# A change to a kernel

A Trainium2 kernel in raw Bass. Each change is traced through the code before it is run; then its result is given, and at the end why.

## The inputs

From the reference program:

~~~python
kernel_name = 'mk_conv_preact_d4_conv_nchw16_r4_77368a'
~~~

The reference program's inputs, by name, type and shape:

~~~text
x: float32 [8, 16, 128, 128]
L0_conv_w_experts: float32 [3, 16, 16, 3, 3]
L0_conv_bias: float32 [16]
L0_conv_fc_w: float32 [3, 16]
L0_conv_fc_b: float32 [3]
L1_conv_weight: float32 [16, 1, 3, 3]
L3_conv_w1: float32 [64, 128]
L3_conv_w2: float32 [64, 64]
L3_conv_w3: float32 [64, 64]
L3_conv_w4: float32 [64, 64]
L3_conv_w5: float32 [64, 64]
~~~

## The kernel

This version passes the check below. Parts that the changes do not touch are left out, as marked.

~~~python
from contextlib import ExitStack
import numpy as np
import concourse.bass as bass
from concourse import mybir
F32 = mybir.dt.float32
F32R = mybir.dt.float32r
ALU = mybir.AluOpType
ACT = mybir.ActivationFunctionType
AX = mybir.AxisListType
B, C, H, W = 8, 16, 128, 128
R = 8
K = H // R
P = R * C
N = K * W
Q = 4
KB = K // Q
CH = KB * W
EXPERTS = 3
HID = 64
M = P // 32
BOX = 17
# ... lines 22 to 57 stand in the diff
        for name, m in parts:
            m = np.asarray(m, np.float32)
            m = m.reshape(m.shape[0], -1)
            CONSTS[name] = (n, at, m.shape[1])
            cols.append(m)
            at += m.shape[1]
        tables.append(np.concatenate(cols, axis=1))
    return tables
def build(nc, x, w_experts, conv_bias, fc_w, fc_b, w_depth, w1, w2, w3, w4, w5, con_early, con_channel, con_late, out):
    with ExitStack() as ctx:
        def sb(name, shape, dtype=F32):
            return ctx.enter_context(nc.sbuf_tensor(name, shape, dtype))
        def pb(name, shape):
            return ctx.enter_context(nc.psum_tensor(name, shape, F32))
        def sem(name):
            return ctx.enter_context(nc.semaphore(name))
        def const(name, rows=None):
            table, at, n = CONSTS[name]
            return tables[table][0:rows or tables[table].shape[0], at:at + n]
        xs = sb("xs", [P, B * N])
# ... lines 78 to 86 stand in the diff
        near_part = [sb(f"near_part{n}", [P, K + 2, W], F32R) for n in range(2)]
        box_mat = sb("box_mat", [P, 3, P], F32R)
        near_mat = sb("near_mat", [P, 3, P], F32R)
        near = sb("near", [P, N])
        near_rest = sb("near_rest", [P, CH], F32R)
        stack = [sb(f"stack{n}", [P, CH], F32R) for n in range(2)]
# ... lines 93 to 97 left out
        NAT = (M + 3) * P
        CHANNEL = con_channel.shape[1]
        LATE = con_late.shape[1]
        wc_in = u_flat[0:C, NAT + CHANNEL:NAT + CHANNEL + EXPERTS * C * 9].rearrange("c (n t) -> c n t", t=9)
        w1raw = g_flat[:, LATE:LATE + P]
        w5raw = g_flat[0:HID, LATE + P:LATE + 2 * P].rearrange("p (a b) -> p a b", b=HID)
        w1eff = g_flat[:, LATE + 2 * P:LATE + 2 * P + C]
        small = g_flat[:, LATE + 2 * P + C:]
        wd_in, bias_in, fcb_in = small[0:C, 0:9], small[0:C, 9:10], small[0:1, 10:10 + EXPERTS]
# ... lines 107 to 122 stand in the diff
        w1T = [sb(f"w1T{n}", [P, M, P], F32R) for n in range(2)]
# ... lines 124 to 133 stand in the diff
        nmax = sb("nmax", [P, 1])
        ex = sb("ex", [P, EXPERTS + 1])
        route = sb("route", [P, EXPERTS])
        pz = pb("pz", [P, M, CH])
        pc = pb("pc", [P, 2, CH])
        po = pb("po", [P, CH])
        psm = pb("psm", [P, 512])
# ... lines 141 to 145 left out
        zeroed = sem("zeroed")
        setup_dve = sem("setup_dve")
        setup_pe = sem("setup_pe")
# ... lines 149 to 151 left out
        norm_step = [sem(f"norm_step{k}") for k in range(4)]
        y0_written = sem("y0_written")
        y1_written = sem("y1_written")
        y2_written = sem("y2_written")
        y3_written = sem("y3_written")
# ... lines 157 to 159 left out
        near_pairs_done = sem("near_pairs_done")
        near_rows = sem("near_rows")
        near_high = sem("near_high")
        near_low = sem("near_low")
# ... lines 164 to 171 stand in the diff
        logits_mm = sem("logits_mm")
        route_exp = sem("route_exp")
        mix_step = sem("mix_step")
        spread_step = sem("spread_step")
# ... lines 176 to 190 left out
        def blocks(t, j):
            return t[:, j * KB:(j + 1) * KB, :]
        def own_rows(t, c):
            return t[:, 1 + c * KB:1 + (c + 1) * KB, :]
        def box_chunk(c):
            return box_sum[:, c % 2, :].rearrange("p (k w) -> p k w", w=PITCH)[:, :, RAD:RAD + W]
        SPLIT = 2
        STACK = 3 * 16
# ... lines 199 to 208 stand in the diff
        def clips(j, q):
            return (1, 3) if isinstance(j, int) and (j == B - 1 or j == B - 2 and q == 0) else ()
        def carried(j, q):
            return isinstance(j, int) and j == B - 1 and q < Q - 1
        def steps(j, q, l, m, counted):
            n = sum(LAYERS * len(counted(i, p)) for i in range(j + 1) for p in range(Q) if (i, p) < (j, q))
            c = counted(j, q)
            return n + l * len(c) + c.index(m) + 1
        def clip_n(j, q, l, m):
            return steps(j, q, l, m, clips)
        def relu_n(j, q, l, m):
            if not isinstance(j, int):
                return zn(j, q, l, m)
            return steps(j, q, l, m, lambda i, p: [a for a in range(M) if a not in clips(i, p)])
        def apart(j, q):
            return isinstance(j, int) and (j, q) >= (B - 3, Q - 1)
        def elus(j, q, l):
# ... lines 226 to 231 stand in the diff
            if p:
                return t - 1, p - 1
            return None if isinstance(t, int) and t == 1 else (t - 2, Q - 1)
        def norm_at(p, conv, mlp):
            return 1 if p > 1 and conv and not mlp else 0
        NEXT = {0: 1, 1: 2, 2: 3}
        def work(t, p, early, late):
            k, i = LAYER[p], t + AHEAD[p]
            return (k, i) if (early if AHEAD[p] else late) else None
        def before(t, p, early, late):
            if p == 0:
                return None if isinstance(t, int) and t < 0 else (1, 0) if isinstance(t, int) and t == 0 else (3, t - 1)
            for q in range(p - 1, -1, -1):
                if work(t, q, early, late):
                    return work(t, q, early, late)
            return (3, t - 1)
        def rounds(eng, one):
# ... lines 249 to 251 left out
            with eng.Fori(2, B - 2) as t:
                one(t, True, True, True, True)
            one(B - 2, True, True, True, False)
            one(B - 1, False, True, True, False)
            one(B, False, False, True, False)
        def spread(eng, i):
            eng.wait_ge(mix_step, i * MIX + MIX)
# ... lines 259 to 277 stand in the diff
            def load(i):
# ... lines 279 to 300 stand in the diff
                             xs[:, bass.ds(j * N, N)].rearrange("p (k w) -> p k w", w=W)).then_inc(out_stored, 16)
            def stack_rests(j, q):
                sp.wait_ge(near_split, SPLIT * (Q * j + q + 1))
                top, bottom = slice(0, HID), slice(HID, P)
                def move(n, to, source, rows):
                    sp.dma_start(stack[n][to, :].bitcast(F32), source[rows, :].bitcast(F32)).then_inc(stack_in, 16)
                move(1, bottom, stack[0], bottom)
                move(1, top, near_rest, bottom)
                sp.wait_ge(stack_in, STACK * (Q * j + q) + 32)
                move(0, bottom, near_rest, top)
            def one(t, early, late, mlp, more):
                if mlp:
                    stack_rests(t - 1, 1)
                    if not (isinstance(t, int) and t == 1):
# ... lines 315 to 325 stand in the diff
                    for i in range(2 + 3 * (t + 1), 5 + 3 * (t + 1)):
# ... lines 327 to 334 stand in the diff
            store(B - 1)
            sp.wait_ge(out_stored, B * LOAD)
        @block.gpsimd
# ... lines 338 to 361 stand in the diff
            def split_near(j, q):
                if q > 0:
                    pool.wait_ge(z_mm, zn(j, q - 1, 0, M - 1))
                elif not (isinstance(j, int) and j == 0):
                    pool.wait_ge(z_mm, zn(j - 1, Q - 1, 0, M - 1))
                pool.wait_ge(conv_evac[3], Q * j + q + 1)
                part = near[:, q * CH:(q + 1) * CH]
                pool.tensor_tensor(stack[0][:, :], part, const("ones")[:, 0:1].to_broadcast([P, CH]), ALU.mult).then_inc(near_split, 1)
                pool.wait_ge(near_split, SPLIT * (Q * j + q) + 1)
                pool.tensor_tensor(near_rest[:, :], part, stack[0][:, :], ALU.subtract).then_inc(near_split, 1)
            def one(t, early, late, mlp, more):
# ... lines 373 to 380 left out
                if early:
                    scales(t + 1, 1)
                if late:
                    lower_box(t, 3)
                if mlp:
                    split_near(t - 1, 2)
                if late:
                    scales(t, 3)
# ... lines 389 to 396 stand in the diff
                    scales(t + 1, 2)
                if late:
                    split_near(t, 0)
# ... lines 400 to 402 left out
        def _(act):
            act.dma_start(tables[1], con_channel).then_inc(s_channel, 16)
            with nc.allow_non_contiguous_dma(reason="small weights, once"):
                act.dma_start(wc_in[:, :, :], w_experts.rearrange("n o c a b -> c (n o) (a b)")).then_inc(s_channel, 16)
                act.dma_start(wd_in[:, :], w_depth.rearrange("c z a b -> c (z a b)")).then_inc(s_channel, 16)
                act.dma_start(bias_in[:, :], conv_bias.rearrange("(c z) -> c z", z=1)).then_inc(s_channel, 16)
                act.dma_start(fcT[:, :], fc_w.rearrange("n c -> c n")).then_inc(s_channel, 16)
            act.dma_start(fcb_in[:, :], fc_b.rearrange("(z n) -> z n", z=1)).then_inc(s_channel, 16)
            for p in range(2):
                act.dma_start(w1raw[p * HID:(p + 1) * HID, :], w1).then_inc(s_weights, 16)
                act.dma_start(w5raw[:, p, :], w5).then_inc(s_weights, 16)
            act.wait_ge(zeroed, 1)
            for p in range(2):
                for l, w in enumerate((w2, w3, w4)):
                    act.dma_start(wnat[p * HID:(p + 1) * HID, M + l, p * HID:(p + 1) * HID], w).then_inc(s_weights, 16)
            def normal0(i):
                act.wait_ge(norm_step[0], i * NORM + NORM)
                act.activation(y0[:, :, 1:W + 1], sample(i).rearrange("p (k w) -> p k w", w=W), ACT.Identity,
                               bias=st[0][:, 1:2], scale=st[0][:, 0:1]).then_inc(y0_written, 1)
                act.wait_ge(y0_written, 3 * i + 1)
                act.copy(y0[:, :, 0:1], y0[:, :, 2:3]).then_inc(y0_written, 1)
# ... lines 424 to 429 stand in the diff
            def round_box(i, c):
                act.wait_ge(box_rows, Q * i + c + 1)
                if c == 0 and not (isinstance(i, int) and i == 0):
                    act.wait_ge(conv_mm[2], Q * i)
                act.copy(own_rows(box_part[0], c), box_chunk(c)).then_inc(box_high, 1)
            def round_near(i, c):
                act.wait_ge(near_rows, Q * i + c + 1)
                if c == 0 and not (isinstance(i, int) and i == 0):
                    act.wait_ge(conv_mm[3], Q * i)
                act.copy(own_rows(near_part[0], c), near_sum[:, c % 2]).then_inc(near_high, 1)
            def softmax_exp(i):
                act.wait_ge(route_step, i * ROUTE + 4)
                act.activation(ex[:, 0:EXPERTS], logit[:, :], ACT.Exp, bias=nmax[:, 0:1],
                               accum_out=ex[:, EXPERTS:EXPERTS + 1]).then_inc(route_exp, 1)
# ... lines 444 to 467 left out
            def one(t, early, late, mlp, more):
                for p in range(4):
                    for l in range(LAYERS):
# ... lines 471 to 482 left out
                        if p == 2 and l >= 2 and late:
# ... lines 484 to 486 left out
            softmax_exp(0)
            rounds(act, one)
        @block.tensor
# ... lines 490 to 499 stand in the diff
                pe.matmul(psm[:, 8:8 + EXPERTS], const("ones", C), fcp[:, :], start=True, stop=True).then_inc(logits_mm, 1)
            def banded(o, mats, parts, j):
                for d in range(3):
                    for n in range(2):
                        last = pe.matmul(o, mats[:, d, :], parts[n][:, j * KB + d:(j + 1) * KB + d, :],
                                         start=d == 0 and n == 0, stop=d == 2 and n == 1)
                return last
            def conv_chunk(i, k, j, last_conv):
                o = pc[:, j % 2, :]
                if j >= 2:
# ... lines 510 to 535 stand in the diff
                    last = banded(o, box_mat, box_part, j)
                else:
                    pe.wait_ge(near_low, Q * i + min(j + 2, Q))
# ... lines 539 to 544 stand in the diff
                    if l == 0:
                        if q > 0:
                            pe.wait_ge(g_written, zn(j, q - 1, LAYERS - 1, m))
                        elif not (isinstance(j, int) and j == 0):
# ... lines 549 to 551 left out
                        for n in range(2):
                            last = pe.matmul(pz[:, m, :], w1T[n][:, m, :], stack[m // 2][:, :], start=n == 0, stop=n == 1)
                        last.then_inc(z_mm, 1)
# ... lines 555 to 558 left out
            def last_layer(j, q):
                pe.wait_ge(g_written, zn(j, q, LAYERS - 1, M - 1))
                for m in range(M):
                    last = pe.matmul(po[32 * m:32 * m + 32, :], w5T[:, :], elus(j, q, LAYERS - 1)[:, m, :],
                                     start=True, stop=True)
                last.then_inc(out_mm, 1)
            def one(t, early, late, mlp, more):
                for p in range(4):
                    conv = work(t, p, early, late)
                    prev = work(t, p - 1, early, late) if p else None
                    for l in range(LAYERS):
# ... lines 570 to 573 left out
                        if l == norm_at(p, conv, mlp) and prev and prev[0] != 3:
                            group_sums(prev[1], NEXT[prev[0]])
                        if p == 0 and l == 3 and more:
# ... lines 577 to 597 stand in the diff
            pe.wait_ge(s_late, 16)
            pe.wait_ge(setup_dve, 2)
            for n in range(M + 3):
                last = pe.transpose(pz[:, :, :].rearrange("p a n -> p (a n)")[:, n * P:(n + 1) * P], wnat[:, n, :], const("ident"))
            last.then_inc(setup_pe, 1)
            pe.matmul(po[:, 16:16 + C], w5raw[:, :, :].rearrange("k p c -> k (p c)"), const("fold", HID),
                      start=True, stop=True).then_inc(setup_pe, 1)
            logits(0)
            rounds(pe, one)
            last_layer(B - 1, Q - 1)
        @block.vector
        def _(dve):
            def setup_natural():
                dve.wait_ge(s_weights, 16 * N_WEIGHT_DMA)
                dve.wait_ge(zeroed, 2)
                dve.tensor_reduce(w1eff[:, :], w1raw[:, :].rearrange("p (c e) -> p c e", e=8), AX.X, ALU.add).then_inc(setup_dve, 1)
                dve.wait_ge(setup_dve, 1)
                for m in range(M):
                    for p in range(2):
                        for at in range(p * C + m % 2 * 2 * C, P, HID):
                            last = dve.tensor_copy(wnat[p * HID:(p + 1) * HID, m, at:at + C], w1eff[p * HID:(p + 1) * HID, :])
                last.then_inc(setup_dve, 1)
            def setup_channels():
                dve.wait_ge(setup_pe, 1)
# ... lines 622 to 630 stand in the diff
                dve.tensor_copy(w1T[0][:, :, :], turned[:, 0:M, :]).then_inc(matrices, 1)
                dve.tensor_copy(wT[:, :, :], turned[:, M:, :]).then_inc(setup_dve, 1)
                dve.wait_ge(matrices, 1)
                dve.tensor_tensor(w1T[1][:, :, :], turned[:, 0:M, :], w1T[0][:, :, :], ALU.subtract).then_inc(matrices, 1)
                dve.wait_ge(setup_pe, 3)
                for p in range(2):
                    dve.tensor_scalar(w5T[p * HID:(p + 1) * HID, p * C:(p + 1) * C], po[p * HID:(p + 1) * HID, 16:16 + C],
                                      0.025, None, ALU.mult).then_inc(setup_dve, 1)
            def setup_depthwise():
                dve.wait_ge(s_late, 16)
                for kh in range(3):
                    for kw in range(3):
                        if kh:
                            dve.wait_ge(setup_dve, 4 + 3 * kh + kw)
                            dve.scalar_tensor_tensor(out=t1[:, kw, :], in0=const(f"tap{kh}"), scalar=wd[:, 3 * kh + kw:3 * kh + kw + 1],
# ... lines 646 to 658 stand in the diff
                dve.wait_ge(stat_step[k], i * STAT + Q)
                dve.nop(nofuse=True)
                dve.bn_aggr(ms[k][:, :], bn[k][:, :, :].rearrange("p q s -> p (q s)")).then_inc(stat_step[k], 1)
                dve.wait_ge(stat_step[k], i * STAT + Q + 1)
# ... lines 663 to 669 stand in the diff
                dve.scalar_tensor_tensor(out=nv[k][:, 0:1], in0=gs[k][:, 0:1], scalar=gs[k][:, 0:1], in1=gs[k][:, 1:2],
                                         op0=ALU.mult, op1=ALU.subtract).then_inc(stat_step[k], 1)
                dve.wait_ge(stat_step[k], i * STAT + Q + 4)
# ... lines 673 to 679 stand in the diff
                dve.wait_ge(logits_mm, i + 1)
                dve.tensor_tensor(logit[:, :], psm[:, 8:8 + EXPERTS], fcb[:, :], ALU.add).then_inc(route_step, 1)
                dve.wait_ge(route_step, i * ROUTE + 3)
                dve.tensor_reduce(nmax[:, :], logit[:, :], AX.X, ALU.max, negate=True).then_inc(route_step, 1)
            def mix(i):
                n = MIX * i
                dve.wait_ge(route_exp, i + 1)
                dve.reciprocal(nmax[:, :], ex[:, EXPERTS:EXPERTS + 1]).then_inc(route_step, 1)
                dve.wait_ge(route_step, i * ROUTE + 5)
# ... lines 689 to 706 stand in the diff
                elif k == 1:
                    ins = dve.tensor_tensor(sample(i, c), o, sample(i, c), ALU.add)
                elif k == 2:
                    ins = dve.scalar_tensor_tensor(out=sample(i, c), in0=o, scalar=1.0 / (BOX * BOX), in1=sample(i, c),
                                                   op0=ALU.mult, op1=ALU.add)
                else:
                    ins = dve.tensor_tensor(near[:, c * CH:(c + 1) * CH].rearrange("p (k w) -> p k w", w=W),
                                            o.rearrange("p (k w) -> p k w", w=W), blocks(y3, c)[:, :, 1:W + 1], ALU.subtract)
                ins.then_inc(conv_evac[k], 1)
            def elu(j, q, l):
# ... lines 717 to 719 left out
                def join(l, m, q=q):
                    dve.wait_ge(exp_done, zn(j, q, l, m))
                    dve.scalar_tensor_tensor(out=elus(j, q, l)[:, m, :], in0=u[:, m, :], scalar=-1.0, in1=pz[:, m, :],
                                             op0=ALU.add, op1=ALU.max).then_inc(g_written, 1)
# ... lines 724 to 738 left out
            def output(j, q):
                dve.wait_ge(out_mm, Q * j + q + 1)
                dve.tensor_tensor(sample(j, q), po[:, :], sample(j, q), ALU.add).then_inc(out_evac, 1)
            def normal2(i):
                dve.wait_ge(norm_step[2], i * NORM + NORM)
                rows = y2[:, BOX:BOX + K * PITCH].rearrange("p (k w) -> p k w", w=PITCH)[:, :, 0:W]
                dve.tensor_scalar(rows, sample(i).rearrange("p (k w) -> p k w", w=W), st[2][:, 0:1], st[2][:, 1:2],
                                  ALU.mult, ALU.add).then_inc(y2_written, 1)
            def box_scan(i, c):
# ... lines 748 to 750 left out
                    dve.wait_ge(box_low, Q * i + c - 1)
                n = KB * PITCH
                dve.tensor_tensor_scan(box_sum[:, c % 2, :], y2[:, c * n + BOX:(c + 1) * n + BOX],
# ... lines 754 to 770 stand in the diff
                    prev = work(t, p - 1, early, late) if p else None
                    for l in range(LAYERS):
                        if mlp:
                            last = part_before(t, p) if l == 0 else None
                            if last and not apart(*last):
                                output(*last)
                            elu(t - 1, p, l)
                            if last and apart(*last):
                                output(*last)
                        if l == norm_at(p, conv, mlp) and prev and prev[0] != 3:
# ... lines 781 to 783 left out
                        if more:
                            if p == 0 and l < 3:
                                for c in ((0,), (1, 2), (3,))[l]:
                                    chunk_stats(t + 2, 0, c)
# ... lines 788 to 791 left out
                            if p == 1 and l == 0:
                                pool_features(t + 2)
                            if p == 1 and l == 2:
# ... lines 795 to 817 stand in the diff
                chunk_stats(0, 0, c)
            merge_stats(0, 0)
# ... lines 820 to 828 left out
            for d, side in enumerate(("above", "own", "below")):
                last = dve.tensor_copy(box_mat[:, d, :], const(f"box_{side}"))
            last.then_inc(matrices, 1)
            for d, side in enumerate(("above", "own", "below")):
                last = dve.tensor_copy(near_mat[:, d, :], const(f"near_{side}"))
# ... lines 834 to 840 stand in the diff
        "L3_conv_w1", "L3_conv_w2", "L3_conv_w3", "L3_conv_w4", "L3_conv_w5"]
def kernel(**inputs):
# ... lines 843 to 846 left out
    given = {name: np.ascontiguousarray(inputs[name]) for name in _INS}
    given["con_early"], given["con_channel"], given["con_late"] = _constants()
    for name, a in given.items():
        arrays[f"in_{name}_dram"] = a
        args.append(nc.dram_tensor(f"in_{name}_dram", a.shape, mybir.dt.from_np(a.dtype), kind="ExternalInput").ap())
    args.append(nc.dram_tensor("out_0_dram", (B, C, H, W), F32, kind="ExternalOutput").ap())
# ... lines 853 to 855 left out
~~~

## The check

Each version is built for the chip and then run in the instruction-level simulator with its race detector on. The run must end, and the outputs must be finite and agree with the reference within bounds. A version can fail by a data race, a semaphore race, a deadlock, NaN or inf, wrong values, a read of memory that it has not written, or a refusal by the build. The simulator fills memory that was never written with NaN and refuses most reads of bytes that still belong to an earlier tile.

## Change 1, to the kernel above

~~~diff
--- before.py
+++ after.py
@@ -22,36 +22,30 @@
 RAD = BOX // 2
 PITCH = W + BOX
 EPS = 1e-5
-HALO = 6 * C
+WIN = 2 * R * C // 4
+ORDER = (0, 2, 1, 3)
 LAYERS = 4
 CONSTS = {}
 def _constants():
     r, c = np.divmod(np.arange(P), C)
     dr = r[None, :] - r[:, None]
     same = c[None, :] == c[:, None]
-    hk = np.arange(P) % (2 * C)
-    below, hc = np.divmod(hk, C)
-    edge = np.where(below, R - 1, 0)[:, None]
+    row = np.arange(P) // C % 4
+    o, oc = np.divmod(np.arange(2 * C), C)
     early = [("group", (c[None, :] // 2 == c[:, None] // 2) / (2 * R)),
-             ("neg_group", (c[None, :] // 2 == c[:, None] // 2) / (-2.0 * R)),
              ("chan", same / R),
              ("neg_half", np.full((P, 1), -0.5)),
-             ("tap_mask", np.stack([np.arange(R)[None, :] == r[:, None] - kh + 1 for kh in range(3)], 1)),
-             ("halo_mask", edge == np.arange(R)[None, :]),
+             ("tap_mask", np.stack([np.arange(2)[None, :] == row[:, None] - kh for kh in range(3)], 1)),
              ("ones", np.ones((P, P)))]
     channel = [("spread", np.arange(C)[:, None] == c[None, :])]
-    for n in range(6):
-        h = np.arange(HALO)[None, :]
-        channel.append((f"spread_halo{n}", (h // C == n) & (h % C == np.arange(C)[:, None])))
     late = [("ident", np.eye(P))]
     for kh in range(3):
-        late.append((f"tap{kh}", same & (dr == 1 - kh)))
-    late.append(("halo_tap", (hc[:, None] == c[None, :]) & (edge == r[None, :])))
+        late.append((f"tap{kh}", (c[:, None] == oc[None, :]) & (row[:, None] == o[None, :] + kh)))
     late += [("box_above", same & (dr <= 0)), ("box_own", same), ("box_below", same & (dr >= 0))]
     late += [("near_above", same & (dr == 1 - R)), ("near_own", same & (abs(dr) <= 1)),
              ("near_below", same & (dr == R - 1))]
-    o = np.arange(P) % HID
-    late.append(("fold", (o // 32 * 8 + o % 8)[:, None] == np.arange(C)[None, :]))
+    f = np.arange(P) % HID
+    late.append(("fold", (f // 32 * 8 + f % 8)[:, None] == np.arange(C)[None, :]))
     tables = []
     for n, parts in enumerate((early, channel, late)):
         at, cols = 0, []
@@ -78,9 +72,9 @@
         y0 = sb("y0", [P, K, W + 2])
         y1 = sb("y1", [P, K, W + 2])
         y2 = sb("y2", [P, K * PITCH + BOX])
-        y3 = sb("y3", [P, K, W + 2])
-        halo0 = sb("halo0", [HALO, K, W])
-        halo1 = sb("halo1", [HALO, K, W])
+        y3 = y1
+        win0 = [sb(f"win0_{n}", [P, K, W + 2]) for n in range(2)]
+        win1 = [sb(f"win1_{n}", [P, K, W + 2]) for n in range(2)]
         box_sum = sb("box_sum", [P, 2, KB * PITCH])
         box_part = [sb(f"box_part{n}", [P, K + 2, W], F32R) for n in range(2)]
         near_sum = box_sum[:, :, :].rearrange("p b n -> p (b n)")[:, 0:2 * CH].rearrange("p (b k w) -> p b k w", k=KB, w=W)
@@ -107,16 +101,11 @@
         tables = [con0[:, :], u_flat[0:C, NAT:NAT + CHANNEL], g_flat[:, 0:LATE]]
         wnat = u_flat[:, 0:NAT].rearrange("p (m n) -> p m n", n=P)
         wc = sb("wc", [P, EXPERTS, C, 9])
-        wh = sb("wh", [HALO, EXPERTS, C])
         wmix = sb("wmix", [P, 2, C * 9])
-        whmix = sb("whmix", [HALO, 2, C])
-        t0 = sb("t0", [P, 3, P])
-        tpart = sb("tpart", [P, 3, 3, P])
-        th0 = sb("th0", [HALO, P])
+        t0 = sb("t0", [P, 3, 2 * C])
+        tpart = sb("tpart", [P, 2, 3, 2 * C])
         wd = sb("wd", [P, 9])
-        wdh = sb("wdh", [HALO, 1])
-        t1 = sb("t1", [P, 3, P])
-        th1 = sb("th1", [HALO, P])
+        t1 = sb("t1", [P, 3, 2 * C])
         bias0 = sb("bias0", [P, 1])
         fcT = sb("fcT", [C, EXPERTS])
         fcb = sb("fcb", [P, EXPERTS])
@@ -124,10 +113,11 @@
         wT = sb("wT", [P, 3, P])
         w5T = sb("w5T", [P, 32])
         bn = [sb(f"bn{k}", [P, Q, 6]) for k in range(4)]
-        ms = [sb(f"ms{k}", [P, 2]) for k in range(4)]
-        gs = [sb(f"gs{k}", [P, 4]) for k in range(4)]
-        nv = [sb(f"nv{k}", [P, 2]) for k in range(4)]
-        st = [sb(f"st{k}", [P, 2]) for k in range(4)]
+        stat = sb("stat", [P, 4, 9])
+        ms = [stat[:, k, 0:2] for k in range(4)]
+        gs = [stat[:, k, 2:5] for k in range(4)]
+        nv = [stat[:, k, 5:7] for k in range(4)]
+        st = [stat[:, k, 7:9] for k in range(4)]
         pooled = sb("pooled", [C, 1])
         fcp = sb("fcp", [C, EXPERTS])
         logit = sb("logit", [P, EXPERTS])
@@ -164,8 +154,8 @@
         matrices = sem("matrices")
         near_split = sem("near_split")
         stack_in = sem("stack_in")
-        halo0_in = sem("halo0_in")
-        halo1_in = sem("halo1_in")
+        win0_in = sem("win0_in")
+        win1_in = sem("win1_in")
         conv_mm = [sem(f"conv_mm{k}") for k in range(4)]
         conv_evac = [sem(f"conv_evac{k}") for k in range(4)]
         route_step = sem("route_step")
@@ -199,10 +189,10 @@
         STAT = Q + 5
         NORM = 2
         ROUTE = 6
-        MIX = 6
-        SPREAD = 6
-        HALO0 = 12 * 16
-        HALO1 = 6 * 16
+        MIX = 3
+        SPREAD = 5
+        WIN0 = 14 * 16
+        WIN1 = 12 * 16
         LOAD = 16
         def zn(j, q, l, m):
             return j * (Q * LAYERS * M) + (q * LAYERS + l) * M + m + 1
@@ -226,6 +216,8 @@
             if l == LAYERS - 1 and apart(j, q):
                 return y0[:, :, :].rearrange("p k w -> p (k w)")[:, 0:M * CH].rearrange("p (m n) -> p m n", n=CH)
             return g
+        PAIR_AT = ((0, 2), (1, 3))
+        EVAC_AT = (((0,), (2,), (1,), (3,)), ((), (0,), (2,), (1, 3)), ((0,), (1,), (2,), (3,)), ((0,), (1,), (2,), (3,)))
         LAYER = (0, 2, 1, 3)
         AHEAD = (1, 0, 1, 0)
         def part_before(t, p):
@@ -259,19 +251,26 @@
             mixed = wmix[:, 0, :].rearrange("p (o a b) -> p a b o", a=3, b=3)
             mask = const("tap_mask").rearrange("p (a r) -> p a r", a=3)
             for kh in range(3):
-                for kw in range(3):
-                    ins = eng.tensor_tensor(
-                        tpart[:, kh, kw, :].rearrange("p (r o) -> p r o", o=C),
-                        mixed[:, kh, kw, :].unsqueeze(1).to_broadcast([P, R, C]),
-                        mask[:, kh, :].unsqueeze(2).to_broadcast([P, R, C]), ALU.mult)
-                ins.then_inc(spread_step, 1)
-            eng.tensor_tensor(th0[:, :].rearrange("p (r o) -> p r o", o=C),
-                               whmix[:, 0, :].unsqueeze(1).to_broadcast([HALO, R, C]),
-                               const("halo_mask", HALO).unsqueeze(2).to_broadcast([HALO, R, C]), ALU.mult).then_inc(spread_step, 1)
-            eng.wait_ge(spread_step, i * SPREAD + 3)
-            eng.tensor_tensor(t0[:, :, :], tpart[:, 0, :, :], tpart[:, 1, :, :], ALU.add).then_inc(spread_step, 1)
-            eng.wait_ge(spread_step, i * SPREAD + 5)
-            eng.tensor_tensor(t0[:, :, :], t0[:, :, :], tpart[:, 2, :, :], ALU.add).then_inc(spread_step, 1)
+                part = tpart[:, kh - 1, :, :] if kh else t0[:, :, :]
+                eng.tensor_tensor(
+                    part.rearrange("p b (r o) -> p b r o", o=C),
+                    mixed[:, kh, :, :].unsqueeze(2).to_broadcast([P, 3, 2, C]),
+                    mask[:, kh, :].unsqueeze(1).unsqueeze(3).to_broadcast([P, 3, 2, C]), ALU.mult).then_inc(spread_step, 1)
+            eng.wait_ge(spread_step, i * SPREAD + 2)
+            eng.tensor_tensor(t0[:, :, :], t0[:, :, :], tpart[:, 0, :, :], ALU.add).then_inc(spread_step, 1)
+            eng.wait_ge(spread_step, i * SPREAD + 4)
+            eng.tensor_tensor(t0[:, :, :], t0[:, :, :], tpart[:, 1, :, :], ALU.add).then_inc(spread_step, 1)
+        def around(y, win, h, last):
+            a, b = h * WIN, WIN - h * WIN
+            lo, hi = h * K // 2, (h + 1) * K // 2
+            first, end = max(lo, 1), min(hi, K - 1)
+            if last:
+                return [(win[1][b + 3 * C:b + 4 * C, lo:end], y[0:C, lo + 1:end + 1])]
+            return [(win[0][b:b + WIN, lo:hi], y[C:5 * C, lo:hi]),
+                    (win[1][a:a + WIN, lo:hi], y[3 * C:7 * C, lo:hi]),
+                    (win[0][a + C:a + WIN, lo:hi], y[0:3 * C, lo:hi]),
+                    (win[0][a:a + C, first:hi], y[7 * C:P, first - 1:hi - 1]),
+                    (win[1][b:b + 3 * C, lo:hi], y[5 * C:P, lo:hi])]
         block = ctx.enter_context(nc.Block())
         @block.sync
         def _(sp):
@@ -279,22 +278,21 @@
                 sp.dma_start(xs[:, bass.ds(i * N, N)].rearrange("p (k w) -> p k w", w=W), xv[i]).then_inc(x_loaded, 16)
             load(0)
             sp.dma_start(tables[0], con_early).then_inc(s_early, 16)
-            def halos0(i):
+            def windows0(i):
                 sp.wait_ge(y0_written, 3 * i + 3)
-                for kw in range(3):
-                    a, b = kw * 2 * C, (kw * 2 + 1) * C
-                    for dst, rows in ((halo0[a:a + C, 1:K], y0[(R - 1) * C:P, 0:K - 1, kw:kw + W]),
-                                      (halo0[a:a + C, 0:1], y0[C:2 * C, 0:1, kw:kw + W]),
-                                      (halo0[b:b + C, 0:K - 1], y0[0:C, 1:K, kw:kw + W]),
-                                      (halo0[b:b + C, K - 1:K], y0[(R - 2) * C:(R - 1) * C, K - 1:K, kw:kw + W])):
-                        sp.dma_start(dst, rows).then_inc(halo0_in, 16)
-            def halos1(i):
-                sp.wait_ge(y1_written, 2 * i + 2)
-                for kw in range(3):
-                    a, b = kw * 2 * C, (kw * 2 + 1) * C
-                    for dst, rows in ((halo1[a:a + C, 1:K], y1[(R - 1) * C:P, 0:K - 1, kw:kw + W]),
-                                      (halo1[b:b + C, 0:K - 1], y1[0:C, 1:K, kw:kw + W])):
-                        sp.dma_start(dst, rows).then_inc(halo1_in, 16)
+                for h in range(2):
+                    for dst, rows in around(y0, win0, h, False) + around(y0, win0, h, True):
+                        sp.dma_start(dst, rows).then_inc(win0_in, 16)
+                sp.dma_start(win0[0][0:C, 0:1], y0[C:2 * C, 0:1]).then_inc(win0_in, 16)
+                sp.dma_start(win0[1][3 * C:4 * C, K - 1:K], y0[6 * C:7 * C, K - 1:K]).then_inc(win0_in, 16)
+            def windows1(i):
+                for h in range(2):
+                    sp.wait_ge(y1_written, 2 * i + h + 1)
+                    for dst, rows in around(y1, win1, h, False):
+                        sp.dma_start(dst, rows).then_inc(win1_in, 16)
+                for h in range(2):
+                    for dst, rows in around(y1, win1, h, True):
+                        sp.dma_start(dst, rows).then_inc(win1_in, 16)
             def store(j):
                 sp.wait_ge(out_evac, Q * j + Q)
                 sp.dma_start(ov[j] if isinstance(j, int) else ov[bass.ds(j, 1)].rearrange("b r c k w -> (b r) c k w"),
@@ -315,11 +313,11 @@
                         store(t - 2)
                     stack_rests(t - 1, 2)
                 if early:
-                    halos1(t + 1)
+                    windows1(t + 1)
                 if mlp:
                     stack_rests(t - 1, 3)
                 if more:
-                    halos0(t + 2)
+                    windows0(t + 2)
                 if late:
                     stack_rests(t, 0)
                 if isinstance(t, int) and t < 1:
@@ -327,8 +325,8 @@
                         sp.wait_ge(x_loaded, LOAD * i)
                         load(i)
             sp.dma_start(tables[2], con_late).then_inc(s_late, 16)
-            halos0(0)
-            sp.wait_ge(zeroed, 3)
+            windows0(0)
+            sp.wait_ge(zeroed, 4)
             sp.wait_ge(x_loaded, LOAD)
             load(1)
             rounds(sp, one)
@@ -338,24 +336,34 @@
         def _(pool):
             pool.memset(wnat[:, :, :], 0.0).then_inc(zeroed, 1)
             pool.memset(w5T[:, :], 0.0).then_inc(zeroed, 1)
-            pool.memset(halo1[:, :, :], 0.0).then_inc(zeroed, 1)
-            for t in (y1, y3):
-                pool.memset(t[:, :, 0:1], 0.0).then_inc(zeroed, 1)
-                pool.memset(t[:, :, W + 1:W + 2], 0.0).then_inc(zeroed, 1)
+            pool.memset(win1[0][:, 0, :], 0.0).then_inc(zeroed, 1)
+            pool.memset(win1[1][:, K - 1, :], 0.0).then_inc(zeroed, 1)
+            for at in (0, W + 1):
+                pool.memset(y1[:, :, at:at + 1], 0.0).then_inc(zeroed, 1)
             pool.memset(y2[:, :], 0.0).then_inc(zeroed, 1)
             for t in (*box_part, *near_part):
                 pool.memset(t[:, 0, :].bitcast(F32), 0.0).then_inc(zeroed, 1)
                 pool.memset(t[:, K + 1, :].bitcast(F32), 0.0).then_inc(zeroed, 1)
-            pool.wait_ge(zeroed, 16)
+            pool.wait_ge(zeroed, 15)
             pool.wait_ge(s_early, 16)
             def scales(i, k):
                 pool.wait_ge(stat_step[k], i * STAT + STAT)
                 pool.tensor_tensor(st[k][:, 0:1], nv[k][:, 1:2], const("neg_half"), ALU.pow).then_inc(norm_step[k], 1)
                 pool.wait_ge(norm_step[k], i * NORM + 1)
-                pool.tensor_tensor(st[k][:, 1:2], gs[k][:, 2:3], st[k][:, 0:1], ALU.mult).then_inc(norm_step[k], 1)
+                pool.nop(nofuse=True)
+                pool.tensor_scalar(st[k][:, 1:2], gs[k][:, 0:1], st[k][:, 0:1], -1.0, ALU.mult, ALU.mult).then_inc(norm_step[k], 1)
             def lower_box(i, c):
                 pool.wait_ge(box_high, Q * i + c + 1)
                 pool.tensor_tensor(own_rows(box_part[1], c), box_chunk(c), own_rows(box_part[0], c), ALU.subtract).then_inc(box_low, 1)
+            def near_sums(i, c):
+                if c == 0:
+                    pool.wait_ge(y3_written, i + 1)
+                if c >= 2:
+                    pool.wait_ge(near_low, Q * i + c - 1)
+                y = blocks(y3, c)
+                pool.tensor_tensor(near_sum[:, c % 2], y[:, :, 0:W], y[:, :, 1:W + 1], ALU.add).then_inc(near_pairs_done, 1)
+                pool.wait_ge(near_pairs_done, Q * i + c + 1)
+                pool.tensor_tensor(near_sum[:, c % 2], near_sum[:, c % 2], y[:, :, 2:W + 2], ALU.add).then_inc(near_rows, 1)
             def lower_near(i, c):
                 pool.wait_ge(near_high, Q * i + c + 1)
                 pool.tensor_tensor(own_rows(near_part[1], c), near_sum[:, c % 2], own_rows(near_part[0], c), ALU.subtract).then_inc(near_low, 1)
@@ -389,8 +397,14 @@
                 if mlp:
                     split_near(t - 1, 3)
                 if late:
-                    for c in range(Q):
-                        lower_near(t, c)
+                    near_sums(t, 0)
+                    near_sums(t, 1)
+                    lower_near(t, 0)
+                    near_sums(t, 2)
+                    lower_near(t, 1)
+                    near_sums(t, 3)
+                    lower_near(t, 2)
+                    lower_near(t, 3)
                 if more:
                     spread(pool, t + 2)
                 if early:
@@ -424,6 +438,8 @@
                 act.copy(y0[:, :, W + 1:W + 2], y0[:, :, W - 1:W]).then_inc(y0_written, 1)
             def normal1(i, half):
                 act.wait_ge(norm_step[1], i * NORM + NORM)
+                if not (isinstance(i, int) and i < 2):
+                    act.wait_ge(conv_evac[3], Q * (i - 1))
                 rows = slice(half * K // 2, (half + 1) * K // 2)
                 act.activation(y1[:, rows, 1:W + 1], sample(i).rearrange("p (k w) -> p k w", w=W)[:, rows, :], ACT.Abs,
                                bias=st[1][:, 1:2], scale=st[1][:, 0:1]).then_inc(y1_written, 1)
@@ -490,10 +506,9 @@
         def _(pe):
             def group_sums(i, k):
                 pe.wait_ge(stat_step[k], i * STAT + Q + 2)
-                pe.matmul(psm[:, 0:2], const("group"), ms[k][:, :], start=True, stop=True)
-                last = pe.matmul(psm[:, 2:3], const("neg_group"), ms[k][:, 0:1], start=True, stop=True)
+                last = pe.matmul(psm[:, 0:2], const("group"), ms[k][:, :], start=True, stop=True)
                 if k == 0:
-                    last = pe.matmul(psm[:, 3:4], const("chan"), ms[k][:, 0:1], start=True, stop=True)
+                    last = pe.matmul(psm[:, 2:3], const("chan"), ms[k][:, 0:1], start=True, stop=True)
                 last.then_inc(sums_mm[k], 1)
             def logits(i):
                 pe.wait_ge(route_step, i * ROUTE + 2)
@@ -510,26 +525,7 @@
                     pe.wait_ge(conv_evac[k], Q * i + j - 1)
                 elif last_conv:
                     pe.wait_ge(conv_evac[last_conv[0]], Q * last_conv[1] + j + 3)
-                if k == 0:
-                    if j == 0:
-                        pe.wait_ge(y0_written, 3 * i + 3)
-                        pe.wait_ge(spread_step, SPREAD * i + SPREAD)
-                    for kw in range(3):
-                        pe.matmul(o, t0[:, kw, :], blocks(y0, j)[:, :, kw:kw + W], start=kw == 0, stop=False)
-                    if j == 0:
-                        pe.wait_ge(halo0_in, HALO0 * i + HALO0)
-                    last = pe.matmul(o, th0[:, :], blocks(halo0, j), start=False, stop=True)
-                elif k == 1:
-                    if j == 0:
-                        if isinstance(i, int) and i == 0:
-                            pe.wait_ge(setup_dve, SETUP_DVE)
-                        pe.wait_ge(y1_written, 2 * i + 2)
-                    for kw in range(3):
-                        pe.matmul(o, t1[:, kw, :], blocks(y1, j)[:, :, kw:kw + W], start=kw == 0, stop=False)
-                    if j == 0:
-                        pe.wait_ge(halo1_in, HALO1 * i + HALO1)
-                    last = pe.matmul(o, th1[:, :], blocks(halo1, j), start=False, stop=True)
-                elif k == 2:
+                if k == 2:
                     pe.wait_ge(box_low, Q * i + min(j + 2, Q))
                     if isinstance(i, int) and i == 0 and j == 0:
                         pe.wait_ge(matrices, 3)
@@ -539,6 +535,27 @@
                     if isinstance(i, int) and i == 0 and j == 0:
                         pe.wait_ge(matrices, 4)
                     last = banded(o, near_mat, near_part, j)
+                last.then_inc(conv_mm[k], 1)
+            def conv_pair(i, k, n, last_conv):
+                if n:
+                    pe.wait_ge(conv_evac[k], Q * i + 2)
+                elif last_conv:
+                    pe.wait_ge(conv_evac[last_conv[0]], Q * last_conv[1] + Q)
+                if n == 0 and k == 0:
+                    pe.wait_ge(spread_step, SPREAD * i + SPREAD)
+                    pe.wait_ge(win0_in, WIN0 * i + WIN0)
+                elif n == 0:
+                    if isinstance(i, int) and i == 0:
+                        pe.wait_ge(setup_dve, SETUP_DVE)
+                    pe.wait_ge(win1_in, WIN1 * i + WIN1)
+                pe.nop(nofuse=True)
+                mat, win = (t1, win1) if k else (t0, win0)
+                for kw in range(3):
+                    for m in range(4):
+                        for h in range(2):
+                            rows = slice((m + h) % 2 * WIN, (m + h) % 2 * WIN + WIN)
+                            last = pe.matmul(pc[2 * C * m:2 * C * m + 2 * C, h, :], mat[rows, kw, :],
+                                             blocks(win[m // 2], n + 2 * h)[rows, :, kw:kw + W], start=kw == 0, stop=kw == 2)
                 last.then_inc(conv_mm[k], 1)
             def layer(j, q, l):
                 for m in range(M):
@@ -577,21 +594,17 @@
                             group_sums(t + 2, 0)
                         if p == 1 and l == 1 and more:
                             logits(t + 2)
-                        if conv:
+                        if conv and conv[0] > 1:
                             conv_chunk(conv[1], conv[0], l, before(t, p, early, late))
+                        elif conv and l in PAIR_AT[conv[0]]:
+                            conv_pair(conv[1], conv[0], PAIR_AT[conv[0]].index(l), before(t, p, early, late))
             def spread_channels():
                 pe.wait_ge(s_channel, 16 * N_CHANNEL_DMA)
                 pe.matmul(pc[:, 0, 0:EXPERTS * C * 9], const("spread", C), wc_in[:, :, :].rearrange("c n t -> c (n t)"),
                           start=True, stop=True)
                 pe.matmul(pc[:, 0, 500:509], const("spread", C), wd_in[:, :], start=True, stop=True)
                 pe.matmul(pc[:, 0, 510:511], const("spread", C), bias_in[:, :], start=True, stop=True)
-                pe.matmul(pc[:, 0, 440:440 + EXPERTS], const("ones", 1), fcb_in[:, :], start=True, stop=True)
-                taps = [2 * below * 3 + kw for kw in range(3) for below in range(2)]
-                for n, tap in enumerate(taps):
-                    pe.matmul(pc[0:HALO, 1, 0:EXPERTS * C], const(f"spread_halo{n}", C), wc_in[:, :, tap], start=n == 0, stop=n == 5)
-                for n, tap in enumerate(taps):
-                    last = pe.matmul(pc[0:HALO, 1, 100:101], const(f"spread_halo{n}", C), wd_in[:, tap:tap + 1], start=n == 0, stop=n == 5)
-                last.then_inc(setup_pe, 1)
+                pe.matmul(pc[:, 0, 440:440 + EXPERTS], const("ones", 1), fcb_in[:, :], start=True, stop=True).then_inc(setup_pe, 1)
             pe.wait_ge(s_early, 16)
             group_sums(0, 0)
             spread_channels()
@@ -622,9 +635,7 @@
                 dve.tensor_copy(wc[:, :, :, :].rearrange("p n o t -> p (n o t)"), pc[:, 0, 0:EXPERTS * C * 9])
                 dve.tensor_copy(wd[:, :], pc[:, 0, 500:509])
                 dve.tensor_copy(bias0[:, :], pc[:, 0, 510:511])
-                dve.tensor_copy(fcb[:, :], pc[:, 0, 440:440 + EXPERTS])
-                dve.tensor_copy(wh[:, :, :].rearrange("p n o -> p (n o)"), pc[0:HALO, 1, 0:EXPERTS * C])
-                dve.tensor_copy(wdh[:, :], pc[0:HALO, 1, 100:101]).then_inc(setup_dve, 1)
+                dve.tensor_copy(fcb[:, :], pc[:, 0, 440:440 + EXPERTS]).then_inc(setup_dve, 1)
             def setup_transposed():
                 dve.wait_ge(setup_pe, 2)
                 turned = pz[:, :, :].rearrange("p a n -> p (a n)")[:, 0:(M + 3) * P].rearrange("p (m n) -> p m n", n=P)
@@ -646,13 +657,12 @@
                                                      in1=t1[:, kw, :], op0=ALU.mult, op1=ALU.add).then_inc(setup_dve, 1)
                         else:
                             dve.tensor_scalar(t1[:, kw, :], const("tap0"), wd[:, kw:kw + 1], None, ALU.mult).then_inc(setup_dve, 1)
-                dve.tensor_scalar(th1[:, :], const("halo_tap", HALO), wdh[:, 0:1], None, ALU.mult).then_inc(setup_dve, 1)
             def chunk_stats(i, k, c):
                 if k == 0:
                     if c == 0:
                         dve.wait_ge(x_loaded, LOAD * i + LOAD)
                 else:
-                    dve.wait_ge(conv_evac[k - 1], Q * i + c + 1)
+                    dve.wait_ge(conv_evac[k - 1], Q * i + (ORDER.index(c) if k < 3 else c) + 1)
                 dve.nop(nofuse=True)
                 dve.bn_stats(bn[k][:, c, :], sample(i, c)).then_inc(stat_step[k], 1)
             def merge_stats(i, k):
@@ -663,7 +673,7 @@
                 dve.scalar_tensor_tensor(out=ms[k][:, 1:2], in0=ms[k][:, 0:1], scalar=ms[k][:, 0:1], in1=ms[k][:, 1:2],
                                          op0=ALU.mult, op1=ALU.add).then_inc(stat_step[k], 1)
             def group_var(i, k):
-                n = 4 if k == 0 else 3
+                n = 3 if k == 0 else 2
                 dve.wait_ge(sums_mm[k], i + 1)
                 dve.tensor_copy(gs[k][:, 0:n], psm[:, 0:n]).then_inc(stat_step[k], 1)
                 dve.wait_ge(stat_step[k], i * STAT + Q + 3)
@@ -673,7 +683,7 @@
                 dve.tensor_scalar(nv[k][:, 1:2], nv[k][:, 0:1], -1.0, EPS, ALU.mult, ALU.add).then_inc(stat_step[k], 1)
             def pool_features(i):
                 dve.wait_ge(norm_step[0], i * NORM + NORM)
-                dve.tensor_scalar(pooled[:, :], gs[0][0:C, 3:4], st[0][0:C, 0:1], st[0][0:C, 1:2], ALU.mult, ALU.add).then_inc(route_step, 1)
+                dve.tensor_scalar(pooled[:, :], gs[0][0:C, 2:3], st[0][0:C, 0:1], st[0][0:C, 1:2], ALU.mult, ALU.add).then_inc(route_step, 1)
                 dve.wait_ge(route_step, i * ROUTE + 1)
                 dve.tensor_scalar(fcp[:, :], fcT[:, :], pooled[:, 0:1], None, ALU.mult).then_inc(route_step, 1)
             def softmax_in(i):
@@ -689,18 +699,18 @@
                 dve.tensor_scalar(route[:, :], ex[:, 0:EXPERTS], nmax[:, 0:1], None, ALU.mult).then_inc(route_step, 1)
                 dve.wait_ge(route_step, i * ROUTE + 6)
                 src = [wc[:, e, :, :].rearrange("p o t -> p (o t)") for e in range(EXPERTS)]
-                srch = [wh[:, e, :] for e in range(EXPERTS)]
                 dve.tensor_scalar(wmix[:, 0, :], src[0], route[:, 0:1], None, ALU.mult).then_inc(mix_step, 1)
-                dve.tensor_scalar(whmix[:, 0, :], srch[0], route[0:HALO, 0:1], None, ALU.mult).then_inc(mix_step, 1)
                 for e in range(1, EXPERTS):
-                    dve.wait_ge(mix_step, n + 2 * e)
+                    dve.wait_ge(mix_step, n + e)
                     dve.scalar_tensor_tensor(out=wmix[:, e % 2, :], in0=src[e], scalar=route[:, e:e + 1],
                                              in1=wmix[:, (e + 1) % 2, :], op0=ALU.mult, op1=ALU.add).then_inc(mix_step, 1)
-                    dve.scalar_tensor_tensor(out=whmix[:, e % 2, :], in0=srch[e], scalar=route[0:HALO, e:e + 1],
-                                             in1=whmix[:, (e + 1) % 2, :], op0=ALU.mult, op1=ALU.add).then_inc(mix_step, 1)
             def evacuate(i, k, c):
-                dve.wait_ge(conv_mm[k], Q * i + c + 1)
-                o = pc[:, c % 2, :]
+                if k < 2:
+                    dve.wait_ge(conv_mm[k], 2 * i + c % 2 + 1)
+                    o = pc[:, c // 2, :]
+                else:
+                    dve.wait_ge(conv_mm[k], Q * i + c + 1)
+                    o = pc[:, c % 2, :]
                 if k == 0:
                     ins = dve.scalar_tensor_tensor(out=sample(i, c), in0=o, scalar=bias0[:, 0:1], in1=sample(i, c),
                                                    op0=ALU.add, op1=ALU.add)
@@ -754,17 +764,10 @@
                                        y2[:, c * n:(c + 1) * n], 0.0, ALU.add, ALU.subtract).then_inc(box_rows, 1)
             def normal3(i):
                 dve.wait_ge(norm_step[3], i * NORM + NORM)
+                if not (isinstance(i, int) and i == B - 1):
+                    dve.wait_ge(win1_in, WIN1 * (i + 2))
                 dve.tensor_scalar(y3[:, :, 1:W + 1], sample(i).rearrange("p (k w) -> p k w", w=W), st[3][:, 0:1],
                                   st[3][:, 1:2], ALU.mult, ALU.add).then_inc(y3_written, 1)
-            def near_sums(i, c):
-                if c == 0:
-                    dve.wait_ge(y3_written, i + 1)
-                if c >= 2:
-                    dve.wait_ge(near_low, Q * i + c - 1)
-                y = blocks(y3, c)
-                dve.tensor_tensor(near_sum[:, c % 2], y[:, :, 0:W], y[:, :, 1:W + 1], ALU.add).then_inc(near_pairs_done, 1)
-                dve.wait_ge(near_pairs_done, Q * i + c + 1)
-                dve.tensor_tensor(near_sum[:, c % 2], near_sum[:, c % 2], y[:, :, 2:W + 2], ALU.add).then_inc(near_rows, 1)
             def one(t, early, late, mlp, more):
                 for p in range(4):
                     conv = work(t, p, early, late)
@@ -795,23 +798,17 @@
                                 softmax_in(t + 2)
                             if p == 2 and l == 0:
                                 mix(t + 2)
-                        if p == 2 and late:
-                            if l == 1:
-                                normal3(t)
-                                near_sums(t, 0)
-                                near_sums(t, 1)
-                            if l == 2:
-                                near_sums(t, 2)
-                            if l == 3:
-                                near_sums(t, 3)
+                        if p == 2 and late and l == 1:
+                            normal3(t)
                         if p == 3 and early:
                             if l == 1:
                                 normal2(t + 1)
                         if conv:
                             k, i = conv
-                            evacuate(i, k, l)
-                            if k < 3:
-                                chunk_stats(i, k + 1, l)
+                            for c in EVAC_AT[k][l]:
+                                evacuate(i, k, c)
+                                if k < 3:
+                                    chunk_stats(i, k + 1, c)
                     if conv and conv[0] < 3:
                         merge_stats(conv[1], conv[0] + 1)
             for c in range(Q):
@@ -834,7 +831,7 @@
             last.then_inc(matrices, 1)
             rounds(dve, one)
             output(B - 1, Q - 1)
-SETUP_DVE = 6 + 9 + 1
+SETUP_DVE = 6 + 9
 N_CHANNEL_DMA = 6
 N_WEIGHT_DMA = 4 + 6
 _INS = ["x", "L0_conv_w_experts", "L0_conv_bias", "L0_conv_fc_w", "L0_conv_fc_b", "L1_conv_weight",
~~~

### Trace

1. The hunks in order.
- Constants: WIN = 64 and ORDER added; `neg_group` and the halo tables dropped; `tap_mask` becomes [P,3,2]; `tap{kh}` has 32 columns.
- Buffers: `y3 = y1`; `win0`, `win1` (two [P,16,130] each) replace the halos; t0, t1, tpart shrink; `stat` packs ms, gs, nv, st.
- Semaphores and counts: win0_in, win1_in; MIX 3, SPREAD 5, WIN0 14·16, WIN1 12·16; PAIR_AT, EVAC_AT.
- `spread` rewritten and `around` added; SP gets windows0/windows1 and `zeroed` 4.
- Pool: memsets, `scales`, and near_sums moved from DVE. ACT: a wait in normal1.
- PE: group_sums, conv_pair, setup. DVE: setup, stats, mix, evacuate, normal3, schedule. SETUP_DVE = 15.

2. Space. The growth is small, but the total is close. Bytes per partition: xs 65536; y0, y1 16640; y2 9348; windows 33280; box_sum 4640; box_part and near_part 36864; box_mat and near_mat 3072; near 8192; near_rest and stack 6144; u and g, if 8192 each, 16384; con0 391·4 = 1564; wc 1728; wmix 1152; t0+tpart+t1 1536; w1T 4096; wT 1536; w5T 128; small ones 652. Sum 212492 against about 208 KiB. Rounding each tensor to 32 bytes adds 276, giving 212768. The declarations of u, g and con0 are left out. The change adds 34960 and removes 34508, net +452 before rounding; packing the statistics saves rounding. It fits on this count.

3. Window geometry. Output quadrant m needs rows 2m-1..2m+2. PE reads `win[m // 2]` at `(m + h) % 2 * WIN`. For h=0, m=0 this is win[0][0:64]: `win[0][a + C:a + WIN]` takes rows 0–2 and `win[0][a:a + C]` takes y[7C:P] one k earlier. m=1 uses b=64 with y[C:5C]; m=2 uses win[1][0:64] with y[3C:7C]; m=3 uses win[1][64:128] with y[5C:P], then y[0:C] one k later. For h=1, a and b swap, matching (m+h)%2. k ranges: first/end are 1/8 for h=0 and 8/15 for h=1. The missing corners are win[0][0:C,0] and win[1][3C:4C,15]. windows0 fills them with reflected rows 1 and 126; the two win1 memsets zero them. Every byte read is written. The counts are 2·6+2 = 14 and 2·6 = 12.

4. Are the pad columns of y1 set before SP reads them, since SP waits only for `zeroed` 4? The pads are increments 5 and 6. SP also waits y1_written, which follows norm_step[1], which Pool issues after `pool.wait_ge(zeroed, 15)`. Total: 2+2+2+1+8 = 15. The win1 memsets are 3 and 4, so SP's 4 covers them. Closed.

5. Weights. Row in window equals o+kh: `np.arange(2) == row - kh` and `row == o + kh` agree. t0 is laid out (kw, o, oc), three free dims per operand. Spread counts: products 1,2,3; add at ≥2 reads t0 and tpart[0]; it makes 4; add at ≥4 makes 5. mix: 1, then waits n+1 and n+2, ending in slot 0, which spread reads. Is t0 overwritten while conv0(t+1) reads it? spread(t+2) waits for mix(t+2), on DVE at p=2, l=0, after all four evacuations of conv0(t+1). Closed. DVE setup: 2+1+1+2 = 6, plus 9 = 15; the tap wait 4+3kh+kw is 7 at kh=1, kw=0, the first t1 product.

6. Statistics. psm[:,0:2] holds mean and second moment, column 2 the channel mean; gs has three columns, n is 3 or 2, pool_features reads 2:3. The shift is gs0·st0·(-1) = -mean·rstd. The pointer scalar st0 is waited for by norm_step i·2+1. Slices 0:2, 2:5, 5:7, 7:9 are disjoint.

7. PE pair. Pair n writes block n+2h into bank h. evacuate reads `pc[:, c // 2, :]` after 2i+c%2+1: c=0,2 need 1 and c=1,3 need 2 at i=0. Middle sample i=3: 7 and 8. Last i=7: 15 and 16. Pair 1 waits conv_evac Q·i+2, so both banks are read. EVAC_AT gives order 0,2,1,3 for conv0 and conv1, matching ORDER.index. The following conv_chunk j=0 waits count 3, which is c=1 from bank 0; j=1 waits 4, which is c=3 from bank 1. No bank is written during its read.

8. Accumulation and tiles. Each (m,h) has start at kw=0. The Trainium skill's PSUM page makes the cleared region bank × quadrant, so the eight interleaved groups are independent. Operands both start at partition 0 or 64, outputs at 32m. Do different row tiles meet? m=0,h=0 uses row tile 0 in bank 0, and m=1,h=0 uses row tile 64 in bank 0. The vendor guide on that page forbids different row tiles in one bank at once, while its measured collision is in one bank × quadrant. A given bank × quadrant here always keeps one row tile, (m+h)%2. This is a remaining risk for a strict bank rule, not an established fault.

9. y3 = y1. Round t: normal1(t+1) writes y1, windows1(t+1) reads it, normal3(t) overwrites it, near_sums(t) and evacuate(t,3) read it, normal1(t+2) overwrites.
- `dve.wait_ge(win1_in, WIN1 * (i + 2))`: i=0 requires 2·192 increments, all of windows1(1). i=7 skips it; samples end at 7, and windows1(7) was waited at i=6.
- `act.wait_ge(conv_evac[3], Q * (i - 1))`: i=2 needs 4, all of conv3(0); i=7 needs 24, all of conv3(5). i=0,1 come before the first normal3.
- Pool's reads precede near_low, then PE, then conv_evac[3].
- normal1(t+1) against windows1(t): norm_step[1] of t+1 follows conv0(t+1), which follows conv1(t), which waited for win1_in. Closed.

10. Does normal3's new wait close a cycle? SP reaches windows1(t+1) after stack_rests(t-1,2), which needs split_near(t-1,2), which needs PE layer (t-1,1,0). None needs DVE past p=2, l=1. ACT's exact place for normal1 is left out, but the old DVE evacuation of conv1 at p=2, l=0 already required both halves. Pair 0 of conv1 at l=1 needs the same windows. No cycle.

11. near_sums on Pool shares box_sum. Order ns0, ns1, ln0, ns2, ln1, ns3, ln2, ln3: ns2 needs near_low 1 and ns3 needs 2, each already queued; ACT's round_near needs near_rows, and at c=0, past sample 0, also conv_mm[3] at Q·i, the previous sample's reads. Does box_scan(t+1) overwrite live data? DVE's normal2(t+1) first waits norm_step[2], from scales(t+1,2), which Pool runs after lower_near(t,3). In the other direction, lower_box(t,3) had waited for ACT's box_high, and near_sums(t,0) waits for y3_written, which follows norm_step[3], from scales(t,3), which Pool runs after lower_box(t,3). Closed.

12. WAR on windows and y0. windows0(t+2) follows windows1(t+1) on SP, whose y1_written implies conv0(t+1) was evacuated. y0's DMA reads finish before pair 0 at PE p=0, l=0, ahead of group_sums(t+2,0) at l=3, which gates normal0(t+2). The `apart` use of y0 starts in round B-2, p=3, after windows0(B-1) was consumed.

13. No fault was found. The riskiest new access is normal3 writing y1 under the windows1 DMAs, closed by `dve.wait_ge(win1_in, WIN1 * (i + 2))`, with the return direction closed by the conv_evac[3] wait. The residual risks are two row tiles in one bank and the thin SBUF margin. The forecast is a pass.

Verdict before the run: it passes the check (chance of passing: 80 in 100).

### Result

The version passed the check. It also gave the right result on a Trainium2 chip.

## Why change 1 passed

A near version failed with a data race:

~~~text
RaceCondition: Serialization hazard (Pool instruction with Q7 core 2 writing SBUF partitions 32-47 then Pool instruction with Q7 core 0 writing SBUF partitions 32-47): the earlier instruction is Pool instruction #6 and engine Pool is only synchronized with Pool instructions through #4 when the current instruction issues; two Q7 cores both reading, or both writing, the same 16 SBUF partitions at the same time can corrupt data and hang the Pool engine (seen on trn2 hardware). Make the Pool engine wait for the earlier instruction's completion before it issues the current one.
Earlier instruction:
[cut]
~~~

From that version to this one:

~~~diff
--- before.py
+++ after.py
@@ -337,6 +337,6 @@
             pool.memset(wnat[:, :, :], 0.0).then_inc(zeroed, 1)
             pool.memset(w5T[:, :], 0.0).then_inc(zeroed, 1)
-            pool.memset(win1[0][0:2 * C, 0, :], 0.0).then_inc(zeroed, 1)
-            pool.memset(win1[1][2 * C:4 * C, K - 1, :], 0.0).then_inc(zeroed, 1)
+            pool.memset(win1[0][:, 0, :], 0.0).then_inc(zeroed, 1)
+            pool.memset(win1[1][:, K - 1, :], 0.0).then_inc(zeroed, 1)
             for at in (0, W + 1):
                 pool.memset(y1[:, :, at:at + 1], 0.0).then_inc(zeroed, 1)
@@ -351,4 +351,5 @@
                 pool.tensor_tensor(st[k][:, 0:1], nv[k][:, 1:2], const("neg_half"), ALU.pow).then_inc(norm_step[k], 1)
                 pool.wait_ge(norm_step[k], i * NORM + 1)
+                pool.nop(nofuse=True)
                 pool.tensor_scalar(st[k][:, 1:2], gs[k][:, 0:1], st[k][:, 0:1], -1.0, ALU.mult, ALU.mult).then_inc(norm_step[k], 1)
             def lower_box(i, c):
@@ -548,4 +549,5 @@
                         pe.wait_ge(setup_dve, SETUP_DVE)
                     pe.wait_ge(win1_in, WIN1 * i + WIN1)
+                pe.nop(nofuse=True)
                 mat, win = (t1, win1) if k else (t0, win0)
                 for kw in range(3):
~~~

The easiest place to break was Pool's setup. Its memsets run back to back, each with `.then_inc(zeroed, 1)` and no wait until `pool.wait_ge(zeroed, 15)`. The message gives the rule: two Q7 cores must not both read, or both write, the same 16 SBUF partitions unless Pool first waits for the earlier instruction. It names partitions, not bytes.

The near version had `pool.memset(win1[1][2 * C:4 * C, K - 1, :], 0.0)`. Its operand starts at partition 32, so core 0 writes 32-47. A full-height memset before it starts at 0 and puts core 2 there. The earlier instruction, #6, is likely the `w5T` memset, perhaps `wnat`. It cannot be `win1[0][0:2 * C, 0, :]`, which stops at partition 31.

This version writes `pool.memset(win1[1][:, K - 1, :], 0.0)`, so every memset in the run starts at 0 and each core keeps its own partitions. The wider zeroed rows also cover bytes that the window DMAs fill later. `sp.wait_ge(zeroed, 4)`, before `rounds(sp, one)`, makes SP wait for both memsets, so no zero lands on copied data.

The other large risk, `y3 = y1`, is held by `dve.wait_ge(win1_in, WIN1 * (i + 2))` and `act.wait_ge(conv_evac[3], Q * (i - 1))`. The two added `nop` lines are not tied to the message, and their separate effect is not run.

The trace in hindsight. The forecast was right. Steps 4 and 9 carry it: the `zeroed` counts (2+2+2+1+8 = 15, SP's 4) and the two waits around `y3 = y1` (2·192 = 384 increments at i=0; 4 at i=2; 24 at i=7) recount correctly. The gap is in step 4, which orders the memsets against SP but does not compare Pool start partitions, the risk that the near version met. The added `nop` lines were not examined either. Step 2 took u, g and con0 from left-out declarations and guessed the rounding; step 10 rested on the unprinted place of normal1. The accepted build settles that the kernel fits. The right result on the chip settles step 8's row-tile doubt for this run only, not as a rule.

To carry over. When Pool memsets or tensor operations are issued without a wait between them, compare the start partitions of their operands: a slice starting at 32 after one that starts at 0 and reaches past partition 31 puts different Q7 cores on the same 16 partitions. For a memset, widening the slice to start at 0 removes this, provided that nothing has filled or used the extra bytes before it and that whoever later fills them waits for the memset.
